# Start-up reordered in a fused attention and mixture-of-experts kernel: split load semaphores, later gate-weight transposes, constants set up after batch 0

A Trainium2 kernel in raw Bass, reviewed for correctness before it was run.

## The reference

~~~python
import numpy as np
import jax
import jax.numpy as jnp
def _softmax(x, axis=-1):
    return jax.nn.softmax(x, axis=axis)
def _gelu(x):
    return jax.nn.gelu(x, approximate=True)
def _silu(x):
    return jax.nn.silu(x)
def _sigmoid(x):
    return jax.nn.sigmoid(x)
def _layernorm(x, axis=-1, eps=1e-05):
    m = jnp.mean(x, axis=axis, keepdims=True)
    v = jnp.var(x, axis=axis, keepdims=True)
    return (x - m) / jnp.sqrt(v + eps)
def _scatter_add(tgt, idx, src, axis=0):
    return tgt.at[idx].add(src)
def _segment_sum(src, seg, n):
    return jax.ops.segment_sum(src, seg, n)
kernel_name = 'mk_seq_postln_d1_jaxref_r4_4b3da6'
def setup_inputs(seed: int=0):
    np.random.seed(seed)
    _w = jnp.asarray
    def _L0_attn_setup():
        import jax, jax.numpy as jnp
        import numpy as np
        EMBED = 256
        HEADS = 16
        HDIM = EMBED // HEADS
        B, S = (4, 1024)
        key = jax.random.key(seed)
        ks = jax.random.split(key, 11)
        scale = 1.0 / np.sqrt(EMBED)
        def lin(k):
            return jax.random.uniform(k, (EMBED, EMBED), jnp.float32, -scale, scale)
        def bias(k):
            return jax.random.uniform(k, (EMBED,), jnp.float32, -scale, scale)
        return {'x': jax.random.normal(ks[0], (B, S, EMBED), jnp.float32), 'Wq': lin(ks[1]), 'bq': bias(ks[2]), 'Wk': lin(ks[3]), 'bk': bias(ks[4]), 'Wv': lin(ks[5]), 'bv': bias(ks[6]), 'Wg': lin(ks[7]), 'bg': bias(ks[8]), 'Wo': lin(ks[9]), 'bo': bias(ks[10])}
    _L0_attn_in = _L0_attn_setup()
    def _L0_ffn_setup():
        import jax, jax.numpy as jnp
        import numpy as np
        from jax import lax
        DIM = 256
        N_EXPERTS = 16
        TOPK = 4
        N_GROUPS = 4
        TOPK_GROUPS = 2
        ROUTE_SCALE = 1.0
        INTER = 128
        SHARED_INTER = 2 * INTER
        def _gate(x, gate_w):
            T = x.shape[0]
            logits = x @ gate_w.T
            scores = jax.nn.softmax(logits.astype(jnp.float32), axis=-1)
            original_scores = scores
            g = scores.reshape(T, N_GROUPS, N_EXPERTS // N_GROUPS)
            group_scores = g.max(axis=-1)
            _, gidx = lax.top_k(group_scores, TOPK_GROUPS)
            gmask = jnp.zeros_like(group_scores).at[jnp.arange(T)[:, None], gidx].set(1.0)
            masked = (g * gmask[..., None]).reshape(T, N_EXPERTS)
            _, indices = lax.top_k(masked, TOPK)
            weights = jnp.take_along_axis(original_scores, indices, axis=1)
            weights = weights * ROUTE_SCALE
            return (weights.astype(x.dtype), indices)
        key = jax.random.key(seed)
        ks = jax.random.split(key, 8)
        s = lambda fan_in: 1.0 / np.sqrt(fan_in)
        return {'x': jax.random.normal(ks[0], (2, 256, DIM), dtype=jnp.float32), 'gate_w': jax.random.normal(ks[1], (N_EXPERTS, DIM), dtype=jnp.float32) * s(DIM), 'w1': jax.random.normal(ks[2], (N_EXPERTS, DIM, INTER), dtype=jnp.float32) * s(DIM), 'w2': jax.random.normal(ks[3], (N_EXPERTS, INTER, DIM), dtype=jnp.float32) * s(INTER), 'w3': jax.random.normal(ks[4], (N_EXPERTS, DIM, INTER), dtype=jnp.float32) * s(DIM), 'ws1': jax.random.normal(ks[5], (DIM, SHARED_INTER), dtype=jnp.float32) * s(DIM), 'ws2': jax.random.normal(ks[6], (SHARED_INTER, DIM), dtype=jnp.float32) * s(SHARED_INTER), 'ws3': jax.random.normal(ks[7], (DIM, SHARED_INTER), dtype=jnp.float32) * s(DIM)}
    _L0_ffn_in = _L0_ffn_setup()
    _d = {'L0_attn_x': _L0_attn_in['x'], 'L0_attn_Wq': _L0_attn_in['Wq'], 'L0_attn_bq': _L0_attn_in['bq'], 'L0_attn_Wk': _L0_attn_in['Wk'], 'L0_attn_bk': _L0_attn_in['bk'], 'L0_attn_Wv': _L0_attn_in['Wv'], 'L0_attn_bv': _L0_attn_in['bv'], 'L0_attn_Wg': _L0_attn_in['Wg'], 'L0_attn_bg': _L0_attn_in['bg'], 'L0_attn_Wo': _L0_attn_in['Wo'], 'L0_attn_bo': _L0_attn_in['bo'], 'L0_ffn_gate_w': _L0_ffn_in['gate_w'], 'L0_ffn_w1': _L0_ffn_in['w1'], 'L0_ffn_w2': _L0_ffn_in['w2'], 'L0_ffn_w3': _L0_ffn_in['w3'], 'L0_ffn_ws1': _L0_ffn_in['ws1'], 'L0_ffn_ws2': _L0_ffn_in['ws2'], 'L0_ffn_ws3': _L0_ffn_in['ws3']}
    _x0 = _d['L0_attn_x']
    _d['L0_attn_x'] = jax.random.normal(jax.random.fold_in(jax.random.key(seed), 1), (8, 512, 256), dtype=_x0.dtype)
    del _x0
    return _d
def reference(L0_attn_x, L0_attn_Wq, L0_attn_bq, L0_attn_Wk, L0_attn_bk, L0_attn_Wv, L0_attn_bv, L0_attn_Wg, L0_attn_bg, L0_attn_Wo, L0_attn_bo, L0_ffn_gate_w, L0_ffn_w1, L0_ffn_w2, L0_ffn_w3, L0_ffn_ws1, L0_ffn_ws2, L0_ffn_ws3):
    def _L0_attn_ref(x, Wq, bq, Wk, bk, Wv, bv, Wg, bg, Wo, bo):
        import jax, jax.numpy as jnp
        import numpy as np
        EMBED = 256
        HEADS = 16
        HDIM = EMBED // HEADS
        B, S = (4, 1024)
        b, s, _ = x.shape
        def split_heads(t):
            return t.reshape(b, s, HEADS, HDIM).transpose(0, 2, 1, 3)
        q = split_heads(x @ Wq + bq)
        k = split_heads(x @ Wk + bk)
        v = split_heads(x @ Wv + bv)
        q = jax.nn.elu(q) + 1.0
        k = jax.nn.elu(k) + 1.0
        kv = jnp.einsum('bhsd,bhse->bhde', k, v)
        attn = jnp.einsum('bhsd,bhde->bhse', q, kv)
        attn = attn.transpose(0, 2, 1, 3).reshape(b, s, EMBED)
        gate = jax.nn.sigmoid(x @ Wg + bg)
        out = gate * attn @ Wo + bo
        return out
    def _L0_ffn_ref(x, gate_w, w1, w2, w3, ws1, ws2, ws3):
        import jax, jax.numpy as jnp
        import numpy as np
        from jax import lax
        DIM = 256
        N_EXPERTS = 16
        TOPK = 4
        N_GROUPS = 4
        TOPK_GROUPS = 2
        ROUTE_SCALE = 1.0
        INTER = 128
        SHARED_INTER = 2 * INTER
        def _gate(x, gate_w):
            T = x.shape[0]
            logits = x @ gate_w.T
            scores = jax.nn.softmax(logits.astype(jnp.float32), axis=-1)
            original_scores = scores
            g = scores.reshape(T, N_GROUPS, N_EXPERTS // N_GROUPS)
            group_scores = g.max(axis=-1)
            _, gidx = lax.top_k(group_scores, TOPK_GROUPS)
            gmask = jnp.zeros_like(group_scores).at[jnp.arange(T)[:, None], gidx].set(1.0)
            masked = (g * gmask[..., None]).reshape(T, N_EXPERTS)
            _, indices = lax.top_k(masked, TOPK)
            weights = jnp.take_along_axis(original_scores, indices, axis=1)
            weights = weights * ROUTE_SCALE
            return (weights.astype(x.dtype), indices)
        shape = x.shape
        xt = x.reshape(-1, DIM)
        T = xt.shape[0]
        weights, indices = _gate(xt, gate_w)
        c = jnp.zeros((T, N_EXPERTS), dtype=xt.dtype)
        c = c.at[jnp.arange(T)[:, None], indices].add(weights)
        h1 = jnp.einsum('td,edi->tei', xt, w1)
        h3 = jnp.einsum('td,edi->tei', xt, w3)
        a = jax.nn.silu(h1) * h3
        y = jnp.einsum('tei,eid,te->td', a, w2, c)
        z = jax.nn.silu(xt @ ws1) * (xt @ ws3) @ ws2
        return (y + z).reshape(shape)
    x = L0_attn_x
    x = _layernorm(x + _L0_attn_ref(x, L0_attn_Wq, L0_attn_bq, L0_attn_Wk, L0_attn_bk, L0_attn_Wv, L0_attn_bv, L0_attn_Wg, L0_attn_bg, L0_attn_Wo, L0_attn_bo), axis=-1)
    x = _layernorm(x + _L0_ffn_ref(x, L0_ffn_gate_w, L0_ffn_w1, L0_ffn_w2, L0_ffn_w3, L0_ffn_ws1, L0_ffn_ws2, L0_ffn_ws3), axis=-1)
    return x
_drawn_inputs = setup_inputs
def setup_inputs(seed=0):
    import zlib
    import numpy as np
    out = dict(_drawn_inputs(seed))
    spreads = {}
    factors = {'L0_attn_bq': 5.237, 'L0_attn_bk': 6.473, 'L0_attn_bo': 64.0}
    for name, (base, spread) in spreads.items():
        noise = np.random.default_rng([zlib.crc32(name.encode()), seed]).standard_normal(out[name].shape)
        drawn = base * np.exp(spread * noise) if base else spread * noise
        out[name] = jnp.asarray(drawn.astype(out[name].dtype))
    for name, factor in factors.items():
        out[name] = (out[name] * factor).astype(out[name].dtype)
    return out
~~~

## The kernel before

This version passed the check below.

Parts that the change does not touch are left out, as marked.

~~~python
from contextlib import ExitStack
import concourse.bass as bass
from concourse import mybir
F32 = mybir.dt.float32
HI = mybir.dt.float16
LO = mybir.dt.bfloat16
U32 = mybir.dt.uint32
I32 = mybir.dt.int32
ALU = mybir.AluOpType
ACT = mybir.ActivationFunctionType
AX_X = mybir.AxisListType.X
P = 128
LN_EPS = 1e-5
HDIM = 16
GROUPS = 4
TOP_GROUPS = 2
TOP_K = 4
TAKEN = -1.0
FILLER = -2.0
GATING_STEPS = 16
GATE_SCALE = 64.0
SLOT_STEPS = 3
RANK_AT = 256
LIST_AT = 320
SUM_FROM = 3
GATHER_FROM = 21
GATHER_HEAD = 12
def attention_and_experts(nc: bass.Bass, x, Wq, bq, Wk, bk, Wv, bv, Wg, bg, Wo, bo,
                          gate_w, w1, w2, w3, ws1, ws2, ws3, plan_consts, out):
    NB, S, D = x.shape
    KC = D // P
    TT = S // P
    E, _, INTER = w1.shape
    SHARED = ws1.shape[1] // INTER
    NCH = SHARED + E
    PAIRS = NCH // 2
    NT = NB * TT
    PAIR = 2 * P
    MOST = NB * S // PAIR
    REGION = (MOST + 1) * PAIR
    SLOTS = PAIR + E * REGION
    NPAIR = NT * TOP_K // 2 + E
    CANDS = E * MOST // P
    RING = 4
    EARLY = NB - 1
    GROUPS_OF_PAIRS = NPAIR // RING
    FILLED = 16 * (1 + E)
# ... lines 48 to 52 left out
    WCOLS = W13 + D
    EG = E // GROUPS
    xs_dram = nc.dram_tensor("expert_in", (SLOTS, D), F32, kind="Internal").ap()
    ys_dram = nc.dram_tensor("expert_out", (NPAIR * PAIR, D), F32, kind="Internal").ap()
    with ExitStack() as ctx:
        def sb(name, shape, dt=F32):
            return ctx.enter_context(nc.sbuf_tensor(name, shape, dt))
        def bank(name):
            return ctx.enter_context(nc.psum_tensor(name, [P, 512], F32))
        def sem(name):
            return ctx.enter_context(nc.semaphore(name))
# ... lines 64 to 87 left out
        kv = sb("kv", [P, TT, 2 * D + KC])
        k_exp = sb("k_exp", [P, TT, D])
        bk_hi = sb("bk_hi", [1, D], HI)
        bk_lo = sb("bk_lo", [1, D], LO)
        bias_heads = sb("bias_heads", [P, KC, P])
        q_exp = sb("q_exp", [P, KC, S])
        q_fm = sb("q_fm", [P, KC, S])
        gate = sb("gate", [P, KC, S])
        b_kv = gate[:, 0, :]
        gw_sb = k_exp[0:E, 0, :]
        gated = sb("gated", [P, KC, S])
        kv_heads = sb("kv_heads", [P, KC, P])
        wait_pad = sb("wait_pad", [P, 1])
        bn = sb("bn", [P, TT, 6])
        mv = sb("mv", [P, TT, 2])
        var_eps = sb("var_eps", [P, TT])
        neg_mean = sb("neg_mean", [P, TT])
        rstd = sb("rstd", [P, TT])
        shift = sb("shift", [P, TT])
# ... lines 107 to 173 left out
        s_act = x_in[:, :, :].rearrange(flat)[:, 0:S]
        a_act = x_in[:, :, :].rearrange(flat)[:, S:2 * S]
        s_pair = kv_heads[:, :, :].rearrange(flat)
        a_pair = bias_heads[:, :, :].rearrange(flat)
        h_banks = [[bank("h1_even"), bank("h3_even")], [bank("h1_odd"), bank("h3_odd")]]
        kv_bank = h_banks[0]
        qg_bank = h_banks[1]
        y_bank = [bank("y0"), bank("y1")]
        t_bank = [bank("t0"), bank("t1")]
        x_loaded, wa_loaded, small_loaded = sem("x_loaded"), sem("wa_loaded"), sem("small_loaded")
        stage_loaded, out_stored = sem("stage_loaded"), sem("out_stored")
        zeros_ready = sem("zeros_ready")
        zero_filled = sem("zero_filled")
        fill_rows_ready, rows_ready = sem("fill_rows_ready"), sem("rows_ready")
        prefixed, slots_step = sem("prefixed"), sem("slots_step")
        dispatched = [sem(f"dispatched{b}") for b in range(NB)]
        xs_loaded = [sem(f"xs_loaded{r}") for r in range(RING)]
        ys_stored = [sem(f"ys_stored{r}") for r in range(RING)]
        y_gathered = [sem(f"y_gathered{i}") for i in range(RING)]
# ... lines 193 to 234 left out
        def _(sp):
            def load_x(b):
                sp.dma_start(x_in[:, :, :], x[b].rearrange("(p t) d -> p t d", p=P)).then_inc(x_loaded, 16)
            def load_stage(m):
                for s, (a1, a3, a2) in enumerate(stage_sources(m)):
                    for k, src in enumerate((a1, a3)):
                        dst = stage[:, s, 0:W13].rearrange("p (c k i) -> p c k i", c=KC, k=2)[:, :, k, :]
                        sp.dma_start(dst,
                                     src.rearrange("(c p) i -> p c i", p=P)).then_inc(stage_loaded, 16)
                    sp.dma_start(stage[:, s, W13:], a2).then_inc(stage_loaded, 16)
            load_x(0)
            for k, w in enumerate((Wk, Wv, Wq, Wg)):
                sp.dma_start(wa_stage[:, :, k * D:(k + 1) * D],
                             w.rearrange("(c p) n -> p c n", p=P)).then_inc(wa_loaded, 16)
            sp.dma_start(b_kv[:, 0:D], bk.partition_broadcast(P)).then_inc(small_loaded, 16)
            sp.dma_start(b_kv[:, D:], bv.partition_broadcast(P)).then_inc(small_loaded, 16)
            sp.dma_start(b_o[:, :], bo.partition_broadcast(P)).then_inc(small_loaded, 16)
            sp.dma_start(wo_sb[:, :, :], Wo.rearrange("(c p) n -> p c n", p=P)).then_inc(small_loaded, 16)
            sp.dma_start(gw_sb[:, :], gate_w).then_inc(small_loaded, 16)
            sp.dma_start(plan_sb[:, :], plan_consts).then_inc(small_loaded, 16)
            load_stage(0)
            def rows_of(dram, row):
                return dram[bass.ds(row, PAIR), :].rearrange("(p t) d -> p t d", p=P)
            def fill_end(i):
                row = sp.value_load(fill_row[0:1, i, :], min_val=0, max_val=SLOTS - PAIR)
                sp.dma_start(rows_of(xs_dram, row), end_zeros).then_inc(zero_filled, 16)
            def next_x(b):
                sp.wait_ge(x_biased, b)
                load_x(b)
            def next_stage(m):
                sp.wait_ge(we_lo_ready, m)
                load_stage(m)
            next_x(1)
            next_stage(1)
            sp.wait_ge(zeros_ready, 1)
            sp.dma_start(xs_dram[0:PAIR, :].rearrange("(p t) d -> p t d", p=P), end_zeros).then_inc(zero_filled, 16)
            next_x(2)
            next_x(3)
# ... lines 273 to 278 left out
            def load_xs(p, r, first=False):
                row = sp.value_load(pair_row[0:1, p, :], min_val=0, max_val=SLOTS - PAIR)
                if not first:
                    sp.wait_ge(xs_transposed, p - RING + 1)
                sp.dma_start(xs[r][:, :, :], rows_of(xs_dram, row)).then_inc(xs_loaded[r], 16)
            sp.wait_ge(fill_rows_ready, 1)
            with sp.Fori(0, E) as i:
                fill_end(i)
            sp.wait_ge(rows_ready, 1)
            for b in range(NB):
                sp.wait_ge(dispatched[b], 16 * TT * TOP_K)
            sp.wait_ge(zero_filled, FILLED)
            sp.wait_ge(kv_summed, NB)
            for r in range(RING):
                load_xs(r, r, first=True)
            for r in range(RING):
                load_xs(RING + r, r)
            with sp.Fori(1, GROUPS_OF_PAIRS // 2) as q2:
                for i in range(2 * RING):
                    load_xs(2 * RING * q2 + i, i % RING)
            sp.wait_ge(out_stored, 16 * NB)
        @block.gpsimd
        def _(pool):
            pool.memset(ident[:, :], 0.0).then_inc(const_step, 1)
            pool.memset(head_mask[:, :, :], 0.5).then_inc(const_step, 1)
            pool.memset(earlier[:, :, :, :], 1.0).then_inc(const_step, 1)
            pool.memset(minus_half[:, :], -0.5).then_inc(const_ready, 1)
            pool.memset(eps[:, :], LN_EPS).then_inc(const_ready, 1)
            pool.memset(masked[:, :, E:], FILLER).then_inc(const_ready, 1)
            pool.wait_ge(const_step, 3)
            pool.affine_select(out=ident[:, :], in_=ident[:, :], compare_op=ALU.not_equal, fill=1.0,
                               base=0, pattern=[[-1, P]], channel_multiplier=1).then_inc(const_ready, 1)
            pool.affine_select(out=earlier[:, :, :, :], in_=earlier[:, :, :, :], compare_op=ALU.is_ge, fill=0.0,
                               base=-1, pattern=[[0, TT], [1, GROUPS], [-1, GROUPS]],
                               channel_multiplier=0).then_inc(const_ready, 1)
            heads = head_mask[:, :, :].rearrange("p c (h e) -> p c h e", e=HDIM)
            pool.affine_select(out=heads, in_=heads, compare_op=ALU.is_ge, fill=0.0, base=0,
                               pattern=[[0, KC], [-HDIM, P // HDIM], [0, HDIM]],
                               channel_multiplier=1).then_inc(const_step, 1)
            pool.wait_ge(const_step, 4)
            pool.affine_select(out=heads, in_=heads, compare_op=ALU.is_ge, fill=0.0, base=HDIM - 1,
                               pattern=[[0, KC], [HDIM, P // HDIM], [0, HDIM]],
                               channel_multiplier=-1).then_inc(const_ready, 1)
            pool.wait_ge(const_ready, 6)
            pool.wait_ge(small_loaded, 16 * 8)
            def rstd_of(ln):
                pool.wait_ge(mv_ready, ln + 1)
                if ln > NB:
                    pool.wait_ge(out_ready, ln - NB)
                pool.tensor_scalar(neg_mean[:, :], mv[:, :, 0], -1.0, None, ALU.mult)
                pool.tensor_tensor(var_eps[:, :], mv[:, :, 1], eps[:, :], ALU.add).then_inc(rstd_step, 1)
                pool.wait_ge(rstd_step, 2 * ln + 1)
                pool.tensor_tensor(rstd[:, :], var_eps[:, :], minus_half[:, :], ALU.pow).then_inc(rstd_step, 1)
                pool.wait_ge(rstd_step, 2 * ln + 2)
                pool.tensor_tensor(shift[:, :], neg_mean[:, :], rstd[:, :], ALU.mult).then_inc(rstd_ready, 1)
            def dispatch(some):
                for k, j in some:
# ... lines 336 to 403 left out
            pool.wait_ge(attended, KC * NB)
            pool.wait_ge(gated_ready, KC * NB)
            pool.wait_ge(zero_filled, FILLED)
            pool.wait_ge(results_ready, 1)
            for k in range(NT):
                gather(k)
            rstd_of(2 * NB - 1)
        @block.scalar
        def _(act):
            act.dma_start(b_q[:, :], bq.rearrange("(c p) -> p c", p=P), allow_slow_non_contiguous=True).then_inc(small_loaded, 16)
            act.dma_start(b_g[:, :], bg.rearrange("(c p) -> p c", p=P), allow_slow_non_contiguous=True).then_inc(small_loaded, 16)
            def xt_hi(b):
                for c in range(KC):
                    act.wait_ge(x_transposed, KC * b + c + 1)
                    act.activation(xT_hi[:, c, b, :], t_bank[c][:, :], ACT.Copy).then_inc(xt_hi_ready, 1)
            def x1t_hi(b):
                for c in range(KC):
                    act.wait_ge(x1_transposed, KC * b + c + 1)
                    act.activation(xT_hi[:, c, b, :], t_bank[c][:, :], ACT.Copy).then_inc(x1t_hi_ready, 1)
            def normalize_x1(b):
                act.wait_ge(rstd_ready, b + 1)
# ... lines 425 to 428 left out
            def split_hi(m):
                act.wait_ge(stage_loaded, 16 * 6 * (m + 1))
                act.activation(we_hi[:, 2 * m, :], stage[:, 0, :], ACT.Copy)
                act.activation(we_hi[:, 2 * m + 1, :], stage[:, 1, :], ACT.Copy).then_inc(we_hi_ready, 1)
            def routing_exp(b):
                act.wait_ge(gating_step, GATING_STEPS * b + 3)
                act.activation(r_exp[:, :, :], r_sub[:, :, :], ACT.Exp, scale=1.0 / GATE_SCALE).then_inc(r_exp_ready, 1)
            def take_kv(b, t, prev):
                act.wait_ge(kv_projected, TT * b + t + 1)
                if prev:
# ... lines 439 to 441 left out
                act.activation(k_exp[:, t, :], kv_bank[t % 2][:, 0:D], ACT.Exp)
                act.activation(values, kv_bank[t % 2][:, D:].rearrange("p (c n) -> p c n", c=KC), ACT.Copy).then_inc(kv_taken, 1)
            def batch(b, prev, prev2, nxt, early=None, mid=None):
                take_kv(b, 0, prev)
                take_kv(b, 1, prev)
                if prev2:
                    routing_exp(b - 2)
                if early is not None:
                    split_hi(early)
                take_kv(b, 2, prev)
                take_kv(b, 3, prev)
                if nxt:
                    xt_hi(b + 1)
                if prev:
                    normalize_x1(b - 1)
                act.wait_ge(small_loaded, 16 * 8)
                def q_parts(c):
                    act.wait_ge(q_projected, KC * b + c + 1)
                    if prev:
                        act.wait_ge(attended, KC * b)
                    act.activation(q_fm[:, c, :], qg_bank[c][:, :], ACT.Relu, bias=b_q[:, c:c + 1])
                    if prev:
                        act.wait_ge(q_ready, KC * b)
                    act.activation(q_exp[:, c, :], qg_bank[c][:, :], ACT.Exp, bias=b_q[:, c:c + 1]).then_inc(q_exp_ready, 1)
                q_parts(0)
                q_parts(1)
                if prev:
                    x1t_hi(b - 1)
                if mid is not None:
                    split_hi(mid)
                for c in range(KC):
                    act.wait_ge(g_projected, KC * b + c + 1)
                    if prev:
                        act.wait_ge(gated_ready, KC * b)
                    act.activation(gate[:, c, :], qg_bank[c][:, :], ACT.Tanh, bias=half_b_g[:, c:c + 1], scale=0.5).then_inc(gate_ready, 1)
            xt_hi(0)
            act.wait_ge(wa_loaded, 16 * 4)
            act.activation(wa_hi[:, :, 0:2 * D], wa_stage[:, :, 0:2 * D], ACT.Copy).then_inc(wa_hi_ready, 1)
            act.activation(wa_hi[:, :, 2 * D:], wa_stage[:, :, 2 * D:], ACT.Copy).then_inc(wa_hi_ready, 1)
            act.wait_ge(small_loaded, 16 * 8)
            act.activation(half_b_g[:, :], b_g[:, :], ACT.Copy, scale=0.5).then_inc(b_g_halved, 1)
            act.wait_ge(b_g_halved, 1)
            act.activation(bk_hi[:, :], b_kv[0:1, 0:D], ACT.Copy).then_inc(bk_hi_ready, 1)
            act.wait_ge(gw_transposed, 1)
            act.activation(gwT_hi, y_bank[0][:, 0:KC * E].rearrange("p (c e) -> p c e", c=KC),
                           ACT.Copy, scale=GATE_SCALE).then_inc(gw_hi_ready, 1)
            batch(0, False, False, True, early=0)
            batch(1, True, False, True, mid=1)
            with act.Fori(2, 5) as b:
                batch(b, True, True, True, early=2 * b - 2, mid=2 * b - 1)
            batch(5, True, True, True, early=2 * 5 - 2)
            batch(6, True, True, True)
            batch(NB - 1, True, True, False)
            routing_exp(NB - 2)
            act.wait_ge(x_biased, NB)
            def shared(g):
# ... lines 498 to 502 left out
                if g >= 2 * SHARED:
                    act.wait_ge(down_done, g // SHARED - 1)
                act.activation(a_hi[g % 4][:, :], a_act, ACT.Copy).then_inc(a_hi_ready, 1)
            shared(0)
            shared(1)
# ... lines 508 to 513 left out
            def xst_hi(g, r):
# ... lines 515 to 517 left out
                act.activation(xsT_hi[r][:, :, :], t_bank[r % 2][:, :].rearrange("p (c n) -> p c n", c=KC),
                               ACT.Copy).then_inc(xst_hi_ready, 1)
            def ys_copy(g, r, group):
                act.wait_ge(ys_ready, g + 1)
                if late(group, 1):
                    act.wait_ge(ys_stored[r], 16 * group)
                act.activation(ys[r][:, :, :], y_bank[r % 2][:, :].rearrange("p (t d) -> p t d", t=2),
                               ACT.Copy).then_inc(ys_copied, 1)
            def ys_store(g, r):
                act.wait_ge(ys_copied, g + 1)
# ... lines 528 to 541 left out
            def pair(g, r, group, ahead=True):
# ... lines 543 to 555 left out
                if late(g, 2):
                    act.wait_ge(ys_ready, g - 1)
                act.activation(aT_hi[r % 2][:, :], a_pair, ACT.Copy).then_inc(at_hi_ready, 1)
            def two_groups(q, norm=None, store=None, last=False):
                for i in range(2 * RING):
# ... lines 561 to 589 left out
        def _(dve):
            def xt_lo(b):
                for c in range(KC):
                    dve.wait_ge(xt_hi_ready, KC * b + c + 1)
                    dve.tensor_tensor(xT_lo[:, c, b, :], t_bank[c][:, :], xT_hi[:, c, b, :],
                                      ALU.subtract).then_inc(xt_lo_ready, 1)
            def x1t_lo(b):
                for c in range(KC):
                    dve.wait_ge(x1t_hi_ready, KC * b + c + 1)
                    dve.tensor_tensor(xT_lo[:, c, b, :], t_bank[c][:, :], xT_hi[:, c, b, :],
                                      ALU.subtract).then_inc(x1t_lo_ready, 1)
            def apply_gate(b, has_prev):
                for c in range(KC):
                    dve.wait_ge(attended, KC * b + c + 1)
                    dve.wait_ge(gate_ready, KC * b + c + 1)
                    if has_prev:
                        dve.wait_ge(wo_projected, 2 * b)
                    dve.scalar_tensor_tensor(gated[:, c, :], gate[:, c, :], 1.0, y_bank[c][:, :], ALU.add, ALU.mult).then_inc(gated_ready, 1)
            def norm_stats(rows, ln):
                for t in range(TT):
# ... lines 610 to 695 left out
            def assign_slots(b):
# ... lines 697 to 711 left out
                dve.wait_ge(slots_step, at + 3)
                dve.tensor_scalar(slots[:, b, :, :], slot8[:, b, :, 0:TOP_K], 1.0, None, ALU.subtract).then_inc(slots_ready, 1)
            def plan_pairs(part):
                if part == 0:
                    dve.wait_ge(we_lo_ready, PAIRS)
                    dve.wait_ge(prefixed, NB + 1)
                    dve.tensor_tensor(by_expert[:, :, :], next_slot[:, 1:, :],
                                      expert_of_cand.unsqueeze(1).to_broadcast([P, NT, E]), ALU.mult).then_inc(plan_step, 1)
                    dve.tensor_scalar(fill_row[:, :, 0], next_slot[0:1, NT, :], 1.0, None,
                                      ALU.subtract).then_inc(fill_rows_ready, 1)
                    dve.wait_ge(plan_step, 1)
                    dve.tensor_reduce(cand_slots[:, :], by_expert[:, :, :], AX_X, ALU.add).then_inc(plan_step, 1)
                if part == 1:
# ... lines 725 to 727 left out
                    dve.wait_ge(plan_step, 3)
                    dve.tensor_tensor(first_in[:, :, :], begun[:, :, 1:], begun[:, :, 0:NT], ALU.subtract).then_inc(begun_ready, 1)
                if part == 2:
                    dve.wait_ge(ranked, 1)
                    dve.scalar_tensor_tensor(cand_rank[:, :, :], t_bank[1][:, RANK_AT:RANK_AT + CANDS * NT].rearrange("p (k b) -> p k b", k=CANDS),
                                             1.0, first_in[:, :, :], ALU.add, ALU.mult).then_inc(plan_step, 1)
                    dve.wait_ge(plan_step, 4)
                    dve.tensor_reduce(cand_pos[:, :], cand_rank[:, :, :], AX_X, ALU.add).then_inc(plan_step, 1)
                if part == 3:
# ... lines 737 to 739 left out
                    dve.tensor_tensor(pos_diag[:, :, :], ident[:, :].unsqueeze(1).to_broadcast([P, CANDS, P]),
                                      cand_pos[:, :].unsqueeze(2).to_broadcast([P, CANDS, P]), ALU.mult).then_inc(cand_at_ready, 1)
                if part == 4:
                    dve.wait_ge(listed, 1)
                    dve.tensor_scalar(pair_row[:, :, 0], t_bank[1][0:1, LIST_AT + NPAIR:LIST_AT + 2 * NPAIR], float(PAIR), None,
                                      ALU.mult).then_inc(rows_ready, 1)
                    dve.tensor_scalar(pair_chunk[:, :, 0], t_bank[1][0:1, LIST_AT:LIST_AT + NPAIR], float(SHARED), None,
                                      ALU.add).then_inc(experts_ready, 1)
# ... lines 748 to 750 left out
            def place_results(part):
# ... lines 752 to 758 left out
                if part == 0:
# ... lines 760 to 764 left out
                    dve.scalar_tensor_tensor(reached(0), of_tiles(0), 0.0, region_row.unsqueeze(1).to_broadcast(every),
                                             ALU.is_gt, ALU.mult).then_inc(place_step, 1)
                if part == 1:
                    dve.wait_ge(place_step, 2)
                    dve.tensor_tensor(index, of_tiles(0), reached(0), ALU.subtract).then_inc(place_step, 1)
                if 2 <= part < 2 + MOST:
                    j = part - 2
                    dve.wait_ge(place_step, 3 if j < 2 else 2 * j + 1)
                    dst = of_tiles(0) if j == 0 else reached(j)
                    width = [P, NT - TT * (j // 2), E]
                    dve.scalar_tensor_tensor(dst, index[:, TT * (j // 2):, :], float(PAIR * j + 1),
                                             pos_step[:, j:j + 1, :].to_broadcast(width), ALU.is_ge, ALU.mult).then_inc(place_step, 1)
                    if j >= 2:
                        dve.wait_ge(place_step, 2 * j)
                        add_reached(j - 1)
                if part == 2 + MOST:
                    dve.wait_ge(place_step, 2 * MOST + 1)
                    add_reached(MOST - 1)
                    dve.wait_ge(place_step, 2 * MOST + 2)
                    dve.scalar_tensor_tensor(of_tiles(0), of_tiles(0), float(PAIR), index, ALU.mult, ALU.add).then_inc(place_step, 1)
                if 3 + MOST <= part < 7 + MOST:
                    dve.wait_ge(place_step, 2 * MOST + 3)
# ... lines 787 to 791 left out
                if part == 7 + MOST:
                    dve.wait_ge(place_step, 2 * MOST + 7)
                    dve.tensor_scalar(result_of[:, :, :, :].rearrange("p b t k -> p (b t) k"),
                                      slot8[:, :, :, 0:TOP_K].rearrange("p b t k -> p (b t) k"), float(PAIR + 1), None,
                                      ALU.subtract).then_inc(results_ready, 1)
            def weigh_slots(i, part):
                rows = slice(8 * i, 8 * (i + 1))
# ... lines 799 to 808 left out
                if part == 1:
                    dve.wait_ge(weight_step, at + 1)
                    tiles = c_all[:, 2 * i:2 * i + 2, :, :].rearrange("p b t e -> p (b t) e")
                    dve.tensor_tensor(match, match, tiles.unsqueeze(2).to_broadcast(by_slot), ALU.mult).then_inc(weight_step, 1)
                if part == 2:
                    dve.wait_ge(weight_step, at + 2)
                    dve.tensor_reduce(c_of_slot[:, rows, :], match, AX_X, ALU.add).then_inc(c_of_slot_ready, 1)
            def batch(b, prev, prev2, nxt, early=None, late_split=None):
# ... lines 817 to 827 left out
                                         ALU.min, ALU.add).then_inc(k_ready, 1)
                if early is not None:
                    split_lo(early)
                for c in range(KC):
                    dve.wait_ge(q_exp_ready, KC * b + c + 1)
                    dve.scalar_tensor_tensor(q_fm[:, c, :], q_exp[:, c, :], 1.0, q_fm[:, c, :],
                                             ALU.min, ALU.add).then_inc(q_ready, 1)
                if prev:
                    x1t_lo(b - 1)
                dve.wait_ge(kv_summed, b + 1)
                if prev:
                    dve.wait_ge(attended, KC * b)
                sums = kv_bank[0][:, :].rearrange("p (c n) -> p c n", c=KC)
                dve.tensor_tensor(kv_heads[:, :, :], sums[:, :, 0:P], head_mask[:, :, :], ALU.mult).then_inc(kv_masked, 1)
                dve.wait_ge(kv_masked, b + 1)
                for c in range(KC):
                    last = dve.scalar_tensor_tensor(kv_heads[:, c, :], bias_heads[:, c, :], sums[:, c, P:P + 1],
                                                    kv_heads[:, c, :], ALU.mult, ALU.add)
                last.then_inc(kv_heads_ready, 1)
                if prev:
                    routing_head(b - 1)
                if prev2:
                    assign_slots(b - 2)
                if late_split is not None:
                    split_lo(late_split)
            xt_lo(0)
            dve.wait_ge(small_loaded, 16 * 8)
            x_plus_bias(0)
            for k in range(2):
                half = slice(2 * D * k, 2 * D * (k + 1))
                dve.wait_ge(wa_hi_ready, k + 1)
                dve.tensor_tensor(wa_lo[:, :, half], wa_stage[:, :, half], wa_hi[:, :, half],
                                  ALU.subtract).then_inc(wa_lo_ready, 1)
            dve.wait_ge(const_ready, 6)
            dve.wait_ge(small_loaded, 16 * 8)
            dve.wait_ge(gw_hi_ready, 1)
            dve.scalar_tensor_tensor(gwT_lo, y_bank[0][:, 0:KC * E].rearrange("p (c e) -> p c e", c=KC), GATE_SCALE,
                                     gwT_hi, ALU.mult, ALU.subtract).then_inc(gw_lo_ready, 1)
            dve.wait_ge(bk_hi_ready, 1)
            dve.tensor_tensor(bk_lo[:, :], b_kv[0:1, 0:D], bk_hi[:, :], ALU.subtract).then_inc(bk_lo_ready, 1)
            dve.tensor_tensor(bias_heads[:, :, :], head_mask[:, :, :], b_kv[:, D:].rearrange("p (c n) -> p c n", c=KC),
                              ALU.mult).then_inc(bias_heads_ready, 1)
            dve.wait_ge(bias_heads_ready, 1)
            for c in range(KC):
                last = dve.memset(kv[:, :, D + c * (P + 1) + P:D + (c + 1) * (P + 1)], 1.0)
            last.then_inc(v_ones_ready, 1)
            dve.tensor_copy(before[:, :], before_f).then_inc(count_consts_ready, 1)
            dve.memset(ones[:, :], 1.0).then_inc(count_consts_ready, 1)
            dve.wait_ge(wa_lo_ready, 2)
            dve.memset(wa_flat[:, :], 0.0).then_inc(zeros_ready, 1)
            dve.tensor_copy(next_slot[:, 0, :], region_start).then_inc(prefixed, 1)
            dve.tensor_copy(cand_hi[:, :], cand_number).then_inc(count_consts_ready, 1)
            dve.memset(begun[:, :, 0:1], 0.0)
            batch(0, False, False, True, early=0)
            batch(1, True, False, True, late_split=1)
            for b in range(2, 5):
                batch(b, True, True, True, early=2 * b - 2, late_split=2 * b - 1)
            batch(5, True, True, True, early=PAIRS - 1)
            batch(6, True, True, True)
            batch(7, True, True, False)
            apply_gate(NB - 1, True)
            def shared_hidden(g):
                dve.wait_ge(silu_ready, g + 1)
                dve.wait_ge(h3_ready, g + 1)
                if g > 0:
                    dve.wait_ge(a_lo_ready, g)
                dve.tensor_tensor(a_act, h_banks[g % 2][1][:, :], s_act, ALU.mult).then_inc(a_ready, 1)
                dve.wait_ge(a_hi_ready, g + 1)
                dve.tensor_tensor(a_lo[g % 4][:, :], a_act, a_hi[g % 4][:, :], ALU.subtract).then_inc(a_lo_ready, 1)
            def add_shared(n):
                dve.wait_ge(dispatched[n], 16 * TT * TOP_K)
# ... lines 899 to 937 left out
            def xst_lo(g, r):
                dve.wait_ge(xst_hi_ready, g + 1)
                dve.tensor_tensor(xsT_lo[r][:, :, :], t_bank[r % 2][:, :].rearrange("p (c n) -> p c n", c=KC),
                                  xsT_hi[r][:, :, :], ALU.subtract).then_inc(xst_lo_ready, 1)
            def pair(g, r, ahead=True, add=(), parts=()):
                if ahead:
                    xst_lo(g + 2, (r + 2) % RING)
                dve.wait_ge(pair_silu_ready, g + 1)
                if late(g, 1):
                    dve.wait_ge(at_lo_ready, g)
                dve.tensor_tensor(a_pair, h_banks[r % 2][0][:, 2 * P:], s_pair, ALU.mult).then_inc(pair_a_ready, 1)
                if add:
                    combine(*add[0])
                for part in parts:
                    part[0](*part[1:])
                dve.wait_ge(at_hi_ready, g + 1)
                dve.tensor_tensor(aT_lo[r % 2][:, :], a_pair, aT_hi[r % 2][:, :], ALU.subtract).then_inc(at_lo_ready, 1)
                if add:
                    combine(*add[1])
            def combine(b, t, j):
# ... lines 958 to 962 left out
                dve.scalar_tensor_tensor(x_all[:, b, t, :], y_got[t][:, j, :], weight, x_all[:, b, t, :],
                                         ALU.mult, ALU.add).then_inc(combined, 1)
                if j == TOP_K - 1:
                    dve.wait_ge(combined, TOP_K * (TT * b + t + 1))
# ... lines 967 to 1000 left out
        def _(pe):
# ... lines 1002 to 1072 left out
            def rank_candidates():
# ... lines 1074 to 1076 left out
                for k in range(CANDS):
                    pe.matmul(rank, ones[:, :], begun[:, k:k + 1, 0:NT].to_broadcast([P, CANDS, NT]), start=False, stop=False)
                pe.matmul(rank[:, 1, :], ones[:, :], first_in[:, 0, :], start=False, stop=True).then_inc(ranked, 1)
            def list_pairs():
                pe.wait_ge(cand_at_ready, 1)
                for k in range(CANDS):
                    pe.matmul(t_bank[1][0:1, LIST_AT:LIST_AT + NPAIR], cand_hi[:, CANDS:], cand_at[:, k, :],
                              start=k == 0, stop=k == CANDS - 1)
                for k in range(CANDS):
                    pe.matmul(t_bank[1][0:1, LIST_AT + NPAIR:LIST_AT + 2 * NPAIR], cand_hi[:, k:k + 1], cand_at[:, k, :],
                              start=k == 0, stop=k == CANDS - 1)
                for k in range(CANDS):
                    last = pe.matmul(t_bank[0][:, k * P:(k + 1) * P], ones[:, :], pos_diag[:, k, :], start=True, stop=True)
                last.then_inc(listed, 1)
            def batch(b, prev, prev2, nxt):
                pe.wait_ge(xt_lo_ready, KC * (b + 1))
                project_kv(b, 0)
                project_kv(b, 1)
                if prev:
                    project_out(b - 1)
                project_kv(b, 2)
                project_kv(b, 3)
                if nxt:
                    pe.wait_ge(x_loaded, 16 * (b + 2))
                if prev2:
                    pe.wait_ge(x1t_lo_ready, KC * (b - 1))
                    pe.wait_ge(gating_step, GATING_STEPS * (b - 2) + 1)
                    pe.wait_ge(prefixed, b - 1)
                if nxt:
                    transpose_x(x_in, x_transposed)
                if prev:
                    pe.wait_ge(gate_ready, KC * b)
# ... lines 1109 to 1114 left out
                    transpose_x(x_all[:, b - 1, :, :], x1_transposed)
                pe.wait_ge(q_exp_ready, KC * b + 1)
                project_features(b, 0, 3 * D, g_projected)
                sum_kv(b)
                pe.wait_ge(q_exp_ready, KC * b + 2)
                project_features(b, 1, 3 * D, g_projected)
                if prev:
                    pe.wait_ge(x1t_lo_ready, KC * b)
                    if prev2:
                        count_tokens(b - 2)
                    route(b - 1)
                    pe.wait_ge(residual_ready, 2 * b)
                attend(b)
            pe.wait_ge(const_ready, 6)
            pe.wait_ge(x_loaded, 16)
            transpose_x(x_in, x_transposed)
            pe.wait_ge(small_loaded, 16 * 8)
            for c in range(KC):
                last = pe.transpose(y_bank[0][:, c * E:(c + 1) * E], gw_sb[:, c * P:(c + 1) * P], ident[0:E, 0:E])
            last.then_inc(gw_transposed, 1)
            pe.wait_ge(wa_lo_ready, 2)
            pe.wait_ge(gw_lo_ready, 1)
            pe.wait_ge(bk_lo_ready, 1)
            pe.wait_ge(v_ones_ready, 1)
            pe.wait_ge(count_consts_ready, 3)
            batch(0, False, False, True)
            batch(1, True, False, True)
            for b in range(2, 5):
                batch(b, True, True, True)
            batch(5, True, True, True)
            batch(6, True, True, True)
            batch(NB - 1, True, True, False)
            def up(g, n, par):
                if late(g, 2):
# ... lines 1149 to 1176 left out
            pe.wait_ge(gating_step, GATING_STEPS * (NB - 2) + 1)
            pe.wait_ge(prefixed, NB - 1)
            transpose_x(x_all[:, NB - 1, :, :], x1_transposed)
            up(3, 1, 1)
# ... lines 1181 to 1185 left out
            up(4, 2, 0)
            pe.wait_ge(prefixed, NB)
            count_tokens(NB - 1)
            up(5, 2, 1)
# ... lines 1190 to 1269 left out
_INS = ["L0_attn_x", "L0_attn_Wq", "L0_attn_bq", "L0_attn_Wk", "L0_attn_bk", "L0_attn_Wv", "L0_attn_bv",
# ... lines 1271 to 1286 left out
def kernel(**inputs):
# ... lines 1288 to 1295 left out
    for name in _INS + ["plan_consts"]:
        a = _np.ascontiguousarray(sources[name])
        arrays[f"in_{name}"] = a
        args.append(nc.dram_tensor(f"in_{name}", a.shape, mybir.dt.from_np(a.dtype), kind="ExternalInput").ap())
    shape = arrays["in_L0_attn_x"].shape
    args.append(nc.dram_tensor("out_0", shape, F32, kind="ExternalOutput").ap())
# ... lines 1302 to 1305 left out
~~~

## The change

The change shortens the prologue so that the key and value projections of batch 0 begin as soon as their own weights and the key bias have arrived. Loads are counted on finer semaphores, the key bias is loaded as a single row, and the gate-weight transpose and its hi/lo split move inside batch 0. Counting constants and the zero block for the expert rows are prepared after batch 0, with only the needed part of the zero block cleared. The gate-weight staging moves from `k_exp` to `q_fm`, which is written later in the batch.

~~~diff
--- before.py
+++ after.py
@@ -93,9 +93,9 @@
         q_exp = sb("q_exp", [P, KC, S])
         q_fm = sb("q_fm", [P, KC, S])
         gate = sb("gate", [P, KC, S])
         b_kv = gate[:, 0, :]
-        gw_sb = k_exp[0:E, 0, :]
+        gw_sb = q_fm[0:E, 0, 0:D]
         gated = sb("gated", [P, KC, S])
         kv_heads = sb("kv_heads", [P, KC, P])
         wait_pad = sb("wait_pad", [P, 1])
         bn = sb("bn", [P, TT, 6])
@@ -179,9 +179,10 @@
         kv_bank = h_banks[0]
         qg_bank = h_banks[1]
         y_bank = [bank("y0"), bank("y1")]
         t_bank = [bank("t0"), bank("t1")]
-        x_loaded, wa_loaded, small_loaded = sem("x_loaded"), sem("wa_loaded"), sem("small_loaded")
+        x_loaded, wkv_loaded, wqg_loaded = sem("x_loaded"), sem("wkv_loaded"), sem("wqg_loaded")
+        bk_loaded, small_loaded = sem("bk_loaded"), sem("small_loaded")
         stage_loaded, out_stored = sem("stage_loaded"), sem("out_stored")
         zeros_ready = sem("zeros_ready")
         zero_filled = sem("zero_filled")
         fill_rows_ready, rows_ready = sem("fill_rows_ready"), sem("rows_ready")
@@ -244,10 +245,9 @@
                     sp.dma_start(stage[:, s, W13:], a2).then_inc(stage_loaded, 16)
             load_x(0)
             for k, w in enumerate((Wk, Wv, Wq, Wg)):
                 sp.dma_start(wa_stage[:, :, k * D:(k + 1) * D],
-                             w.rearrange("(c p) n -> p c n", p=P)).then_inc(wa_loaded, 16)
-            sp.dma_start(b_kv[:, 0:D], bk.partition_broadcast(P)).then_inc(small_loaded, 16)
+                             w.rearrange("(c p) n -> p c n", p=P)).then_inc(wkv_loaded if k < 2 else wqg_loaded, 16)
             sp.dma_start(b_kv[:, D:], bv.partition_broadcast(P)).then_inc(small_loaded, 16)
             sp.dma_start(b_o[:, :], bo.partition_broadcast(P)).then_inc(small_loaded, 16)
             sp.dma_start(wo_sb[:, :, :], Wo.rearrange("(c p) n -> p c n", p=P)).then_inc(small_loaded, 16)
             sp.dma_start(gw_sb[:, :], gate_w).then_inc(small_loaded, 16)
@@ -319,9 +319,9 @@
             pool.affine_select(out=heads, in_=heads, compare_op=ALU.is_ge, fill=0.0, base=HDIM - 1,
                                pattern=[[0, KC], [HDIM, P // HDIM], [0, HDIM]],
                                channel_multiplier=-1).then_inc(const_ready, 1)
             pool.wait_ge(const_ready, 6)
-            pool.wait_ge(small_loaded, 16 * 8)
+            pool.wait_ge(small_loaded, 16 * 7)
             def rstd_of(ln):
                 pool.wait_ge(mv_ready, ln + 1)
                 if ln > NB:
                     pool.wait_ge(out_ready, ln - NB)
@@ -409,8 +409,9 @@
                 gather(k)
             rstd_of(2 * NB - 1)
         @block.scalar
         def _(act):
+            act.dma_start(b_kv[0:1, 0:D], bk.partition_broadcast(1)).then_inc(bk_loaded, 16)
             act.dma_start(b_q[:, :], bq.rearrange("(c p) -> p c", p=P), allow_slow_non_contiguous=True).then_inc(small_loaded, 16)
             act.dma_start(b_g[:, :], bg.rearrange("(c p) -> p c", p=P), allow_slow_non_contiguous=True).then_inc(small_loaded, 16)
             def xt_hi(b):
                 for c in range(KC):
@@ -453,13 +454,16 @@
                 if nxt:
                     xt_hi(b + 1)
                 if prev:
                     normalize_x1(b - 1)
-                act.wait_ge(small_loaded, 16 * 8)
                 def q_parts(c):
                     act.wait_ge(q_projected, KC * b + c + 1)
                     if prev:
                         act.wait_ge(attended, KC * b)
+                    elif c == 0:
+                        act.wait_ge(gw_transposed, 1)
+                        act.activation(gwT_hi, y_bank[0][:, 0:KC * E].rearrange("p (c e) -> p c e", c=KC),
+                                       ACT.Copy, scale=GATE_SCALE).then_inc(gw_hi_ready, 1)
                     act.activation(q_fm[:, c, :], qg_bank[c][:, :], ACT.Relu, bias=b_q[:, c:c + 1])
                     if prev:
                         act.wait_ge(q_ready, KC * b)
                     act.activation(q_exp[:, c, :], qg_bank[c][:, :], ACT.Exp, bias=b_q[:, c:c + 1]).then_inc(q_exp_ready, 1)
@@ -472,20 +476,21 @@
                 for c in range(KC):
                     act.wait_ge(g_projected, KC * b + c + 1)
                     if prev:
                         act.wait_ge(gated_ready, KC * b)
+                    else:
+                        act.wait_ge(bias_heads_ready, 1)
                     act.activation(gate[:, c, :], qg_bank[c][:, :], ACT.Tanh, bias=half_b_g[:, c:c + 1], scale=0.5).then_inc(gate_ready, 1)
             xt_hi(0)
-            act.wait_ge(wa_loaded, 16 * 4)
+            act.wait_ge(wkv_loaded, 16 * 2)
             act.activation(wa_hi[:, :, 0:2 * D], wa_stage[:, :, 0:2 * D], ACT.Copy).then_inc(wa_hi_ready, 1)
+            act.wait_ge(bk_loaded, 16)
+            act.activation(bk_hi[:, :], b_kv[0:1, 0:D], ACT.Copy).then_inc(bk_hi_ready, 1)
+            act.wait_ge(wqg_loaded, 16 * 2)
             act.activation(wa_hi[:, :, 2 * D:], wa_stage[:, :, 2 * D:], ACT.Copy).then_inc(wa_hi_ready, 1)
-            act.wait_ge(small_loaded, 16 * 8)
+            act.wait_ge(small_loaded, 16 * 7)
             act.activation(half_b_g[:, :], b_g[:, :], ACT.Copy, scale=0.5).then_inc(b_g_halved, 1)
             act.wait_ge(b_g_halved, 1)
-            act.activation(bk_hi[:, :], b_kv[0:1, 0:D], ACT.Copy).then_inc(bk_hi_ready, 1)
-            act.wait_ge(gw_transposed, 1)
-            act.activation(gwT_hi, y_bank[0][:, 0:KC * E].rearrange("p (c e) -> p c e", c=KC),
-                           ACT.Copy, scale=GATE_SCALE).then_inc(gw_hi_ready, 1)
             batch(0, False, False, True, early=0)
             batch(1, True, False, True, mid=1)
             with act.Fori(2, 5) as b:
                 batch(b, True, True, True, early=2 * b - 2, mid=2 * b - 1)
@@ -833,8 +838,12 @@
                     dve.scalar_tensor_tensor(q_fm[:, c, :], q_exp[:, c, :], 1.0, q_fm[:, c, :],
                                              ALU.min, ALU.add).then_inc(q_ready, 1)
                 if prev:
                     x1t_lo(b - 1)
+                if not prev:
+                    dve.wait_ge(gw_hi_ready, 1)
+                    dve.scalar_tensor_tensor(gwT_lo, y_bank[0][:, 0:KC * E].rearrange("p (c e) -> p c e", c=KC), GATE_SCALE,
+                                             gwT_hi, ALU.mult, ALU.subtract).then_inc(gw_lo_ready, 1)
                 dve.wait_ge(kv_summed, b + 1)
                 if prev:
                     dve.wait_ge(attended, KC * b)
                 sums = kv_bank[0][:, :].rearrange("p (c n) -> p c n", c=KC)
@@ -849,37 +858,35 @@
                 if prev2:
                     assign_slots(b - 2)
                 if late_split is not None:
                     split_lo(late_split)
+            for c in range(KC):
+                last = dve.memset(kv[:, :, D + c * (P + 1) + P:D + (c + 1) * (P + 1)], 1.0)
+            dve.memset(ones[:, :], 1.0).then_inc(v_ones_ready, 1)
             xt_lo(0)
-            dve.wait_ge(small_loaded, 16 * 8)
-            x_plus_bias(0)
-            for k in range(2):
+            def weights_lo(k):
                 half = slice(2 * D * k, 2 * D * (k + 1))
                 dve.wait_ge(wa_hi_ready, k + 1)
                 dve.tensor_tensor(wa_lo[:, :, half], wa_stage[:, :, half], wa_hi[:, :, half],
                                   ALU.subtract).then_inc(wa_lo_ready, 1)
-            dve.wait_ge(const_ready, 6)
-            dve.wait_ge(small_loaded, 16 * 8)
-            dve.wait_ge(gw_hi_ready, 1)
-            dve.scalar_tensor_tensor(gwT_lo, y_bank[0][:, 0:KC * E].rearrange("p (c e) -> p c e", c=KC), GATE_SCALE,
-                                     gwT_hi, ALU.mult, ALU.subtract).then_inc(gw_lo_ready, 1)
+            weights_lo(0)
             dve.wait_ge(bk_hi_ready, 1)
             dve.tensor_tensor(bk_lo[:, :], b_kv[0:1, 0:D], bk_hi[:, :], ALU.subtract).then_inc(bk_lo_ready, 1)
+            weights_lo(1)
+            dve.wait_ge(small_loaded, 16 * 7)
+            x_plus_bias(0)
+            dve.wait_ge(const_ready, 6)
             dve.tensor_tensor(bias_heads[:, :, :], head_mask[:, :, :], b_kv[:, D:].rearrange("p (c n) -> p c n", c=KC),
                               ALU.mult).then_inc(bias_heads_ready, 1)
-            dve.wait_ge(bias_heads_ready, 1)
-            for c in range(KC):
-                last = dve.memset(kv[:, :, D + c * (P + 1) + P:D + (c + 1) * (P + 1)], 1.0)
-            last.then_inc(v_ones_ready, 1)
-            dve.tensor_copy(before[:, :], before_f).then_inc(count_consts_ready, 1)
-            dve.memset(ones[:, :], 1.0).then_inc(count_consts_ready, 1)
-            dve.wait_ge(wa_lo_ready, 2)
-            dve.memset(wa_flat[:, :], 0.0).then_inc(zeros_ready, 1)
-            dve.tensor_copy(next_slot[:, 0, :], region_start).then_inc(prefixed, 1)
-            dve.tensor_copy(cand_hi[:, :], cand_number).then_inc(count_consts_ready, 1)
-            dve.memset(begun[:, :, 0:1], 0.0)
+            def count_consts():
+                dve.wait_ge(wa_lo_ready, 2)
+                dve.memset(wa_flat[:, 0:2 * D], 0.0).then_inc(zeros_ready, 1)
+                dve.tensor_copy(before[:, :], before_f).then_inc(count_consts_ready, 1)
+                dve.tensor_copy(next_slot[:, 0, :], region_start).then_inc(prefixed, 1)
+                dve.tensor_copy(cand_hi[:, :], cand_number).then_inc(count_consts_ready, 1)
+                dve.memset(begun[:, :, 0:1], 0.0)
             batch(0, False, False, True, early=0)
+            count_consts()
             batch(1, True, False, True, late_split=1)
             for b in range(2, 5):
                 batch(b, True, True, True, early=2 * b - 2, late_split=2 * b - 1)
             batch(5, True, True, True, early=PAIRS - 1)
@@ -1087,16 +1094,24 @@
                               start=k == 0, stop=k == CANDS - 1)
                 for k in range(CANDS):
                     last = pe.matmul(t_bank[0][:, k * P:(k + 1) * P], ones[:, :], pos_diag[:, k, :], start=True, stop=True)
                 last.then_inc(listed, 1)
+            def transpose_gates():
+                pe.wait_ge(small_loaded, 16 * 7)
+                for c in range(KC):
+                    last = pe.transpose(y_bank[0][:, c * E:(c + 1) * E], gw_sb[:, c * P:(c + 1) * P], ident[0:E, 0:E])
+                last.then_inc(gw_transposed, 1)
             def batch(b, prev, prev2, nxt):
                 pe.wait_ge(xt_lo_ready, KC * (b + 1))
                 project_kv(b, 0)
                 project_kv(b, 1)
                 if prev:
                     project_out(b - 1)
                 project_kv(b, 2)
                 project_kv(b, 3)
+                if not prev:
+                    transpose_gates()
+                    pe.wait_ge(wa_lo_ready, 2)
                 if nxt:
                     pe.wait_ge(x_loaded, 16 * (b + 2))
                 if prev2:
                     pe.wait_ge(x1t_lo_ready, KC * (b - 1))
@@ -1120,24 +1135,22 @@
                 project_features(b, 1, 3 * D, g_projected)
                 if prev:
                     pe.wait_ge(x1t_lo_ready, KC * b)
                     if prev2:
+                        if isinstance(b, int) and b == 2:
+                            pe.wait_ge(count_consts_ready, 2)
                         count_tokens(b - 2)
                     route(b - 1)
                     pe.wait_ge(residual_ready, 2 * b)
+                else:
+                    pe.wait_ge(gw_lo_ready, 1)
                 attend(b)
             pe.wait_ge(const_ready, 6)
             pe.wait_ge(x_loaded, 16)
             transpose_x(x_in, x_transposed)
-            pe.wait_ge(small_loaded, 16 * 8)
-            for c in range(KC):
-                last = pe.transpose(y_bank[0][:, c * E:(c + 1) * E], gw_sb[:, c * P:(c + 1) * P], ident[0:E, 0:E])
-            last.then_inc(gw_transposed, 1)
-            pe.wait_ge(wa_lo_ready, 2)
-            pe.wait_ge(gw_lo_ready, 1)
+            pe.wait_ge(wa_lo_ready, 1)
             pe.wait_ge(bk_lo_ready, 1)
             pe.wait_ge(v_ones_ready, 1)
-            pe.wait_ge(count_consts_ready, 3)
             batch(0, False, False, True)
             batch(1, True, False, True)
             for b in range(2, 5):
                 batch(b, True, True, True)
~~~

## The check

The check is the build for the chip, then a run in the instruction-level simulator with its race detector on. The run must end, and the outputs must be finite and agree with the reference within bounds. The ways it can end:

A. it passes
B. a data race: two accesses to the same memory (SBUF, PSUM or DRAM) that nothing orders, a PSUM bank conflict among them
C. a semaphore race: a wait that different increments can meet, or an increment or clear that is not ordered with a wait and can change what the wait sees
D. deadlock or hang: instructions wait on each other for ever, whether the build finds the cycle, the simulator stops, or the run times out
E. NaN or inf turns up in an output or on the way
F. wrong values: finite, but they differ from the reference by more than the check allows
G. a read of memory that was never written or still holds another tile's data, or an access out of bounds
H. the build refuses the kernel: no space, an operand or instruction that the hardware rules do not allow, or a check of the builder such as low-precision accumulation
I. the chip stops the program with an error

## The review, before the run

**Load counts.** `small_loaded` now receives bv, bo, Wo, gate_w and plan_consts from SP, and bq and bg from ScalarE. That is 7 DMAs, and every visible wait is `16 * 7`. `wkv_loaded` and `wqg_loaded` each get two DMAs and are waited at `16 * 2`; `bk_loaded` gets one. Every wait is for the full count, so no partial DMA completion can meet it.

**`gw_sb` in `q_fm[0:E, 0, 0:D]`.** The DMA writes it, and PE reads it after `pe.wait_ge(small_loaded, 16 * 7)`. The first overwrite is the Relu of `q_parts(0)`, which follows `act.wait_ge(gw_transposed, 1)`. The old home, `k_exp`, is now written earlier by `take_kv`, and nothing visible needs it by then.

**`y_bank[0]`.** The order is PE transposes, ScalarE copy (`gw_transposed`), VectorE read (`gw_hi_ready`), then `attend(0)` behind `pe.wait_ge(gw_lo_ready, 1)`. Between the transposes and `attend(0)`, the visible PE work targets the t, qg and kv banks. There is no bank conflict, and `route(0)` in batch 1 inherits the order for `gwT_hi` and `gwT_lo`.

**`b_kv` in `gate[:, 0, :]`.** Its readers are `bk_hi` (ScalarE), `bk_lo` and `bias_heads` (VectorE). The first Tanh into `gate` now waits for `bias_heads_ready`. VectorE increments that after `bk_lo`, so all three readers are covered. Only row 0 of the key half is loaded, and only row 0 is visibly read.

**`bias_heads` on VectorE.** The direct wait on `bias_heads_ready` is gone, and a same-engine read still needs an order. `dve.wait_ge(kv_masked, b + 1)` waits on a later VectorE instruction just before the read, so the earlier write has completed. The passing version already relied on in-order completion, for example the Relu of `q_fm` before the increment on `q_exp`.

**Weights.** PE starts with `wa_lo_ready` 1, which covers columns `0:2 * D`, all that the key and value projections need. It waits for 2 before the query and gate projections. `kv` ones and `ones` share `v_ones_ready`, incremented by the last memset.

**Deadlock.**
- SP blocks on `zeros_ready` until VectorE finishes batch 0. By then SP has issued `next_x(1)` and `next_stage(1)`, which need only `x_biased` 1 and `we_lo_ready` 1, and both come before the block. Batch 0 needs nothing later from SP.
- VectorE waits for `gw_hi_ready` after both `q_exp_ready` waits. ScalarE produces it in `q_parts(0)`, and PE transposed before projecting q. `attend(0)` needs `gw_lo_ready` and the masked kv, and VectorE produces both without needing `attend(0)`. There is no cycle.

**Counting constants.** `count_consts_ready` has two increments, from `before` and `cand_hi`. PE waits for 2 at `b == 2`, and its loop is a Python `range`, so the `isinstance` test holds. `prefixed` 1 comes from the copy before `cand_hi`, so later prefix steps that depend on `count_tokens(0)` follow it. Batch 0 and `route(0)` do not visibly need these constants.

**Zero block.** The memset shrinks to `wa_flat[:, 0:2 * D]`, 512 columns. `rows_of` gives `[P, 2, D]`, also 512 columns, so the size matches. `wa_lo_ready` 2 implies that ScalarE and VectorE have both finished reading `wa_stage`. SP waits for `zeros_ready` before its first zero store.

**Numerics.** The arithmetic is the same; only the order changed.

**Least trusted place.** This is the narrowed and delayed memset together with the delayed copies out of the plan constants. The definitions of `end_zeros`, `before_f` and `cand_number` are not shown. An `end_zeros` at another offset would give wrong rows, and a plan view reused in batch 0 would race or give wrong values. Sizes match, and other plan views such as `expert_of_cand` are read much later, so the plan tile appears to persist. A hidden wait still at `16 * 8` would hang, but every shown site was converted.

Chances: A 87%, B 4%, C 1%, D 3%, E 0.5%, F 2%, G 1%, H 1%, I 0.5%.

Forecast: A.

## The result

The version passed the check. It also gave the right result on a Trainium2 chip.

## Which parts matter

Each of these was run through the same check:

- the change without its part at lines 861 to 1099 (from `dve.wait_ge(const_ready, 6)`) of the kernel before: deadlocked ("DeadlockException: Deadlock detected! / simulate(): machine quiescent with 29 timeline(s) still parked — deadlock: /   core 0 I-1804: parked on SemWait { wait: SyncWait { sync_type: semaphore, id: 146, ant_name: Some("kv_projected"), wait_mode: sem_ge_imm, wait_value: Some(1), wait_reg: None }, receive_overhead_ns: 8 }")

## Why

The full version passed. It holds because the waits that the change moved or renumbered can be met, and, as far as the printed lines show, each still stands between a writer and the next user.

**Load counts.** `small_loaded` now gets seven DMAs: bv, bo, Wo, gate_w and the plan constants from SP, bq and bg from ScalarE. Its maximum is 16 * 7 = 112, which is what the new waits ask for. `wkv_loaded` and `wqg_loaded` get two DMAs each and are waited at `16 * 2`. All are full counts. The Trainium skill's page on DMA says that only the full count means all data has landed.

**The run with a part left out.** It removed the changes from the old `dve.wait_ge(const_ready, 6)` down to the PE `batch` and kept the rest. It deadlocked, with a wait for `kv_projected` at 1 among the parked ones. The code gives this chain:

- On VectorE, the moved memsets and `xt_lo(0)` come first. `weights_lo` is then defined but not called, because its calls are in the removed part. The old `dve.wait_ge(small_loaded, 16 * 8)` follows and asks for 128, where 112 is the most.
- On PE, `pe.wait_ge(wa_lo_ready, 1)` stands before `batch(0, False, False, True)`, and nothing increments `wa_lo_ready`.
- On ScalarE, `take_kv(0, 0)` opens batch 0 with `act.wait_ge(kv_projected, TT * b + t + 1)`, which is 1. The projection it waits for is behind PE's wait.

There are at least two breaks here: the count of 128, and the missing `weights_lo` calls. Either would stop VectorE or PE. The removed part also holds `transpose_gates`, and the old transposes are gone with another part, so `gw_transposed` would never rise. The run does not separate these.

**Gate weights in `q_fm`.** PE reads `gw_sb` in `transpose_gates`, and ScalarE's Relu into `q_fm` comes after `act.wait_ge(gw_transposed, 1)`. Had `gw_sb` stayed in `k_exp[0:E, 0, :]`, the Exp in `take_kv(0, 0)` would write those bytes with no wait on the transposes, which PE now issues after the four `project_kv` calls of batch 0. That slip was not run.

**`y_bank[0]`.** The chain is transposes, `gw_transposed`, ScalarE copy, `gw_hi_ready`, VectorE read, then `pe.wait_ge(gw_lo_ready, 1)` before `attend(b)`. The body of `attend` is left out, and VectorE raises `kv_heads_ready` after its read as well, so whether `attend(0)` could overwrite the bank too early without that last wait is not shown (not run).

**`b_kv` in `gate`.** The first Tanh now follows `act.wait_ge(bias_heads_ready, 1)`. VectorE raises that semaphore on `bias_heads`, after `bk_lo`, and it waited for `bk_hi_ready` before `bk_lo`, which covers ScalarE's `bk_hi`. The wait orders Tanh's write after these reads; whether waits in lines left out would order them too is not shown (not run).

**Weights and constants.** PE starts on `wa_lo_ready` 1, the key and value half, and waits for 2 before the query and gate projections. SP waits on `zeros_ready`, which now comes after VectorE's batch 0. The loads that batch 0 needs are issued ahead of that wait. `count_consts_ready` has two increments, waited for at `b == 2`, before `count_tokens(0)`. The cleared 512 columns equal the `[P, 2, D]` that `rows_of` addresses.

**Not settled.** `end_zeros`, `wa_flat` and the plan views are defined in lines left out, so their layout rests on the pass alone. The slips marked above were not run, and no timing is shown.

## On a chip

The version gave the right result on a Trainium2 chip, so for that run nothing is left open. The Trainium skill's page on PSUM says a collision can return wrong data near the edge of the overlap window even without the error; nothing shown suggests that here.

## The review in hindsight

The review was right. The step that decided it was counting the increments: seven DMAs on `small_loaded` against waits of `16 * 7`, then following SP past its later `zeros_ready` wait and finding that batch 0 needs nothing from beyond it.

It named "A hidden wait still at `16 * 8` would hang" as a remaining risk. The run with a part left out contains just such a wait, in VectorE's old prologue, and it deadlocked, although missing increments of `wa_lo_ready` would stall PE there as well. The checks of `gw_sb`, `b_kv` and `y_bank[0]` each name the reader, the next writer and the wait between them, and the pass agrees with them. No real flaw shows. What it called least trusted rests on definitions in lines left out, and it said so.

## What to carry to other kernels

When a semaphore loses an increment, recount its maximum and compare it with the wait on every engine, because a wait left above the new maximum can never be met. When work moves from a prologue into a batch, check that the producer, its increment and the consumer's wait moved together: here the run that kept only some of them deadlocked. For DMA semaphores, wait for the full count of the transfers you need and of any other transfer on the same semaphore that no wait puts behind them: by the Trainium skill's page on DMA, a smaller count does not tell which bytes have landed.
